# A change to a kernel

A Trainium2 kernel in raw Bass. Each change is traced through the code before it is run; then its result is given, and at the end why.

## The inputs

The reference program's inputs, by name, type and shape:

~~~text
x: float32 [8, 256, 512]
ctx_2048: float32 [8, 256, 512]
L0_xattn_gamma: float32 []
L0_ffn_gate_up_packed: int32 [2816, 64]
L0_ffn_gate_up_scales: float16 [4, 2816]
L0_ffn_down_packed: int32 [512, 176]
L0_ffn_down_scales: float16 [11, 512]
L1_xattn_Wq: float32 [512, 512]
L1_xattn_bq: float32 [512]
L1_xattn_Wkv: float32 [512, 1024]
L1_xattn_bkv: float32 [1024]
L1_xattn_Wp: float32 [512, 512]
L1_xattn_bp: float32 [512]
L1_ffn_w1: float32 [2048, 512]
L1_ffn_b1: float32 [2048]
L1_ffn_w2: float32 [512, 2048]
L1_ffn_b2: float32 [512]
~~~

## The kernel

This version passes the check below. Parts that the changes do not touch are left out, as marked.

~~~python
from contextlib import ExitStack
import concourse.bass as bass
from concourse import mybir
F32 = mybir.dt.float32
F16 = mybir.dt.float16
# ... lines 6 to 11 stand in the diff
P = 128
B, SEQ, DM = 8, 256, 512
TOK = B * SEQ
NT = TOK // P
CH = DM // P
D0 = 32
HT = P // D0
H1, D1 = 16, 32
FI = 1408
FG = FI // P
FF = 2048
FC = FF // P
TC = 512
NTC = TOK // TC
TPC = TC // P
WS = 8
WP = FF * DM // P // WS
LN_EPS = 1e-5
RMS_EPS = 1e-6
Q_EPS = 1e-8
ROUND = 1.5 * 2.0 ** 23
SIGN_AND_VALUE = 0x81C00000 - 2 ** 32
# ... lines 34 to 39 stand in the diff
class Counter:
    def __init__(self, eng, sem, base=0):
        self.eng, self.sem, self.base, self.n = eng, sem, base, 0
    def count(self, ins):
        ins.then_inc(self.sem, 1)
        self.n += 1
        return self.base + self.n
    def link(self, ins):
        self.eng.wait_ge(self.sem, self.count(ins))
def wait(eng, sem, n):
    if not isinstance(n, int) or n > 0:
        eng.wait_ge(sem, n)
def wait_before(eng, sem, n, passed):
    wait(eng, sem, n)
# ... lines 54 to 59 left out
def newton(v, own, ve, y, t):
    own.link(v.tensor_tensor(t, y, y, ALU.mult))
    own.link(v.tensor_tensor(t, t, ve, ALU.mult))
    own.link(v.tensor_scalar(t, t, -0.5, 1.5, ALU.mult, ALU.add))
    own.link(v.tensor_tensor(y, y, t, ALU.mult))
def inverse_root(v, own, ve, y, t):
    own.link(v.tensor_scalar(y.bitcast(I32), ve.bitcast(I32), 1, None, ALU.logical_shift_right))
    own.link(v.tensor_scalar(y.bitcast(I32), y.bitcast(I32), -1.0, ROOT_GUESS, ALU.mult, ALU.add))
    for _ in range(3):
        newton(v, own, ve, y, t)
def normaliser(v, own, env):
# ... lines 71 to 74 left out
    own.link(v.tensor_scalar(ve[:, :], mv[:, :, 1], LN_EPS, None, ALU.add))
    inverse_root(v, own, ve[:, :], rstd[:, :], tmp[:, :])
def build(nc, x_in, ctx_in, ctxT_in, gamma_in, gu_in, gus_in, dn_in, dns_in, wq_in, bq_in, wkv_in,
          bkv_in, wp_in, bp_in, w1_in, b1_in, w2_in, b2_in, out):
    with ExitStack() as ctx:
        def sb(name, shape, dt):
            return ctx.enter_context(nc.sbuf_tensor(name, shape, dt))
# ... lines 82 to 91 left out
        env["part"], env["shift"] = sb("part", [P, 1], I32), sb("shift", [P, 1], I32)
        constants(env, gamma_in)
        ffn = ctx.enter_context(ExitStack())
        env["raw_gu"] = ffn.enter_context(nc.sbuf_tensor("raw_gu", [P, CH, 2 * FI], I32))
        env["w_gu"] = ffn.enter_context(nc.sbuf_tensor("w_gu", [P, CH, 2 * FI], F16))
# ... lines 97 to 100 left out
        env["KT"] = sb("KT", [P, H1, TOK], BF16)
# ... lines 102 to 107 left out
            env["V"] = asb("V", [P, H1, NT, D1], BF16)
# ... lines 109 to 111 left out
            env["q_scale"] = asb("q_scale", [P, NT * H1], F32)
            queries(env, wq_in, bq_in)
            env["e_sum"] = asb("e_sum", [P, NT * H1 * 2], F32)
# ... lines 115 to 117 left out
def constants(env, gamma_in):
    nc, gamma = env["nc"], env["gamma"]
    with ExitStack() as ctx:
# ... lines 121 to 124 left out
        block = ctx.enter_context(nc.Block())
        @block.vector
        def _(v):
            v.wait_ge(numbered, 1)
            v.tensor_scalar(shift[:, :], part[:, :], 7, 2, ALU.bitwise_and,
                            ALU.logical_shift_left).then_inc(numbered, 1)
            v.wait_ge(numbered, 2)
            v.tensor_scalar(shift[:, :], shift[:, :], 28, None, ALU.bitwise_xor)
        @block.sync
        def _(sp):
            sp.dma_start(gamma[:, :], gamma_in.partition_broadcast(P)).then_inc(g_loaded, 16)
            sp.wait_ge(g_loaded, 16)
        @block.gpsimd
        def _(pool):
            pool.iota(part[:, :], pattern=[[0, 1]], base=0, channel_multiplier=1).then_inc(numbered, 1)
            pool.memset(env["ones_f"][:, :], 1.0)
            pool.memset(env["id_f"][:, :], 0.0).then_inc(blank, 1)
            pool.memset(env["id_b"][:, :], 0.0).then_inc(blank, 1)
            pool.wait_ge(blank, 2)
            for m in (env["id_f"], env["id_b"]):
                pool.affine_select(out=m[:, :], in_=m[:, :], compare_op=ALU.not_equal, fill=1.0, base=0,
                                   pattern=[[-1, P]], channel_multiplier=1)
def mix_rows(env, x_in, ctx_in, ctxT_in, gu_in):
# ... lines 148 to 150 left out
    NU = HT * LC
    with ExitStack() as ctx:
        def sb(name, shape, dt):
            return ctx.enter_context(nc.sbuf_tensor(name, shape, dt))
        def pb(name, shape, dt):
            return ctx.enter_context(nc.psum_tensor(name, shape, dt))
        def sem(name):
            return ctx.enter_context(nc.semaphore(name))
# ... lines 159 to 179 left out
        prob = sb("prob", [P, 4, DM], F32)
        weighed = [sb(f"weighed{i}", [P, DM], F32) for i in range(2)]
        e_sums = [sb(f"e_sums{i}", [P, DM], F32) for i in range(2)]
        rinv = sb("rinv", [P, DM], F32)
        psS = [pb(f"psS{i}", [P, DM], F32) for i in range(2)]
        psT = [pb(f"psT{i}", [P, DM], F32) for i in range(2)]
        psO = [pb(f"psO{i}", [P, DM], F32) for i in range(2)]
        psM = pb("psM", [3, NU, P], BF16)
# ... lines 188 to 195 left out
        scored, maxed = sem("m_scored"), sem("m_maxed")
        parts_ready, turned, mrow_ready = sem("m_parts"), sem("m_turned"), sem("m_mrow")
        tscored, exped, pv_done = sem("m_tscored"), sem("m_exped"), sem("m_pv_done")
        o_read, inverted, mixed_s, added = sem("m_o_read"), sem("m_inverted"), sem("m_mixed"), sem("m_added")
        block = ctx.enter_context(nc.Block())
# ... lines 201 to 203 left out
        def _(sp):
# ... lines 205 to 235 left out
        def _(pool):
# ... lines 237 to 249 left out
            def keys(j, b):
# ... lines 251 to 254 left out
            def finish(j, b):
                pool.wait_ge(inverted, HT * (j + 1))
                pool.tensor_tensor(weighed[b][:, :], weighed[b][:, :], rinv[:, :], ALU.mult).then_inc(mixed_s, 1)
                wait_before(pool, mixed_s, j + 1, pool_passed)
                xt = flat(x_sb[:, :, :])[:, bass.ds(j * DM, DM)]
                pool.tensor_tensor(xt, xt, weighed[b][:, :], ALU.add).then_inc(added, 1)
# ... lines 261 to 273 left out
        def _(act):
            def roots(j):
# ... lines 276 to 278 left out
                act.activation(ys[:, :], lnv[:, :], ACT.Exp, scale=-0.5).then_inc(ys_ready, 1)
            def exp(j, n):
# ... lines 281 to 283 left out
                act.activation(prob[:, n % 4, :], psT[n % 2][:, :], ACT.Exp,
                               scale=float(D0) ** -0.5).then_inc(exped, 1)
            def high_keys(j, b):
                act.wait_ge(c_in_s[b], 32 * (j - b) + 64)
                wait(act, k_sub_ready, j)
                act.activation(k_hi[:, :, :], cs[b][:, :, :], ACT.Copy).then_inc(k_own, 1)
            def mask_keys(j):
                act.wait_ge(k_own, j + 1)
                wait(act, k_ready, j)
                act.activation(k_sub[:, :, :], k_hi[:, :, :], ACT.Copy, scale=k_lo[:, :]).then_inc(k_sub_ready, 1)
            def collect(j, b, h):
# ... lines 295 to 298 left out
                act.activation(weighed[b][h * D0:(h + 1) * D0, :], psO[h % 2][h * D0:(h + 1) * D0, :],
                               ACT.Copy, scale=gamma[h * D0:(h + 1) * D0, :]).then_inc(o_read, 1)
                act.activation(e_sums[b][h * D0:(h + 1) * D0, :], psO[h % 2][other:other + D0, :],
                               ACT.Copy).then_inc(o_read, 1)
# ... lines 303 to 327 left out
        def _(v):
# ... lines 329 to 430 left out
        def _(pe):
            def score(j, b, n):
                h, c = n // LC, n % LC
                g = NU * j + n
                if n == 0:
                    pe.wait_ge(q_ready, j + 1)
                    pe.wait_ge(k_ready, j + 1)
                wait(pe, maxed, g - 1)
                pe.matmul(psS[n % 2][:, :], qs[b][:, h, c * P:(c + 1) * P], ks[b][:, h, :],
                          start=True, stop=True).then_inc(scored, 1)
# ... lines 441 to 451 left out
            def weigh(j, b, n):
                h, c = n // LC, n % LC
                if n == 0:
                    pe.wait_ge(v_in_s[b], 32 * (j - b) + 64)
                pe.wait_ge(exped, NU * j + n + 1)
                if c == 0:
                    wait(pe, o_read, 2 * (HT * j + h - 1))
                pe.matmul(psO[h % 2][:, :], vs[b][:, c, h, :], prob[:, n % 4, :],
                          start=(c == 0), stop=(c == LC - 1)).then_inc(pv_done, 1)
# ... lines 461 to 493 left out
def gated_ffn(env, gus_in, dn_in, dns_in):
    nc, x_sb, id_f, mv, rstd = (env[n] for n in ("nc", "x_sb", "id_f", "mv", "rstd"))
    with ExitStack() as ctx:
        def sb(name, shape, dt):
            return ctx.enter_context(nc.sbuf_tensor(name, shape, dt))
        def pb(name, shape, dt):
            return ctx.enter_context(nc.psum_tensor(name, shape, dt))
        def sem(name):
            return ctx.enter_context(nc.semaphore(name))
# ... lines 503 to 513 left out
        junk = sb("g_junk", [P, DM], BF16)
# ... lines 515 to 523 left out
        block = ctx.enter_context(nc.Block())
# ... lines 525 to 531 left out
        def _(sp):
            sp.dma_start(gu_half[:, :, :], gus_in).then_inc(scales_loaded, 16)
            sp.dma_start(raw_dn[:, :, :], dn_in.rearrange("(g p) n -> p g n", p=P)).then_inc(dn_loaded, 16)
            sp.dma_start(flat(dn_scale[:, :, :]), dns_in.partition_broadcast(P)).then_inc(dn_loaded, 16)
        @block.gpsimd
        def _(pool):
            def turn(t, last=False):
                for p in range(FG):
                    m = FG * t + p
                    for i in SIDES:
                        a, b = part_sum[0][i][p % 3], part_sum[1][i][p % 3]
                        pool.wait_ge(folded, 4 * m + 2 * i + 2)
                        pool.tensor_tensor(a[:, :], a[:, :], b[:, :], ALU.add).then_inc(totalled, 1)
            over_chunks(pool, turn)
        @block.vector
        def _(v):
            def normalise(t, k):
                wait(v, turned, TPC * t - TPC + 1 + k)
                at = t * TPC + k
                v.tensor_scalar(xn[k][:, :], flat(x_sb[:, :, :])[:, bass.ds(at * DM, DM)],
                                flat(mv[:, :, :])[:, bass.ds(2 * at, 1)], rstd[:, bass.ds(at, 1)],
                                ALU.subtract, ALU.mult).then_inc(xn_ready, 1)
# ... lines 554 to 558 left out
            def unpack_down():
# ... lines 560 to 565 left out
                v.scalar_tensor_tensor(out=words.bitcast(F32), in0=words.bitcast(F32), scalar=2.0 ** 126,
                                       in1=flat(dn_scale[:, :, :]), op0=ALU.mult,
                                       op1=ALU.mult).then_inc(dn_steps, 1)
            def hidden(t, p):
# ... lines 570 to 573 left out
                v.tensor_tensor(hT[:, p, :], part_sum[0][0][p % 3][:, :], part_sum[0][1][p % 3][:, :],
                                ALU.mult).then_inc(h_ready, 1)
# ... lines 576 to 580 left out
            def finish(t, k):
                xt = flat(x_sb[:, :, :])[:, bass.ds((t * TPC + k) * DM, DM)]
                v.scalar_tensor_tensor(out=xt, in0=y[k][:, :], scalar=root[:, k:k + 1], in1=xt,
                                       op0=ALU.mult, op1=ALU.add).then_inc(added, 1)
            def after(t, k):
                at = t * TPC + k
                wait_before(v, added, at + 1, dve_passed)
                v.bn_stats(flat(env["stats"][:, :, :])[:, bass.ds(at * 6, 6)],
                           flat(x_sb[:, :, :])[:, bass.ds(at * DM, DM)]).then_inc(after_s, 1)
            def turn(t, first=False, last=False):
                for p in range(FG):
                    n = 2 * (FG * t + p)
                    for i in SIDES:
                        for g in (2, 3):
# ... lines 595 to 597 left out
                            v.scalar_tensor_tensor(out=acc[:, :], in0=psG[g][:, :],
                                                   scalar=gu_scale[:, i * FG + p, g:g + 1], in1=acc[:, :],
                                                   op0=ALU.mult, op1=ALU.add).then_inc(folded, 1)
# ... lines 601 to 634 left out
        def _(act):
            def high_part(t, k):
                act.wait_ge(turned, TPC * t + k + 1)
                if k == 0:
                    wait(act, grouped, 2 * CH * FG * t)
                act.activation(xT[0][:, :, k * P:(k + 1) * P], psX[k % 2][:, :, :],
                               ACT.Copy).then_inc(hi_ready, 1)
# ... lines 642 to 645 left out
            def turn(t, last=False):
                for p in range(FG):
# ... lines 648 to 650 left out
                    for i in SIDES:
                        for g in (0, 1):
                            act.wait_ge(grouped, CH * (n + i) + g + 1)
                            act.activation(part_sum[g][i][p % 3][:, :], psG[g][:, :], ACT.Copy,
                                           scale=gu_scale[:, i * FG + p, g:g + 1]).then_inc(scaled, 1)
# ... lines 656 to 658 left out
                for k in range(TPC):
# ... lines 660 to 662 left out
                    act.activation(y[k][:, :], psY[k % 2][:, :], ACT.Copy).then_inc(squared, 1)
                    wait(act, squared, 2 * (TPC * t + k))
                    act.activation(junk[:, :], psY[k % 2][:, :], ACT.Square,
                                   accum_out=square[:, k:k + 1]).then_inc(squared, 1)
# ... lines 667 to 674 left out
        def _(pe):
            def transpose(t, k):
# ... lines 677 to 680 left out
                last.then_inc(turned, 1)
            def turn(t, first=False, last=False):
# ... lines 683 to 695 left out
                for k in range(TPC):
                    wait(pe, squared, 2 * (TPC * t + k - 1))
                    for f in range(FG):
                        mm = pe.matmul(psY[k % 2][:, :], hT[:, f, k * P:(k + 1) * P], w_dn[:, f, :],
                                       start=(f == 0), stop=(f == FG - 1))
                    mm.then_inc(y_done, 1)
# ... lines 702 to 710 left out
def keys_values(env, ctxT_in, wkv_in, bkv_in):
    nc, KT, V, v_scale, id_f, id_b = (env[n] for n in ("nc", "KT", "V", "v_scale", "id_f", "id_b"))
    with ExitStack() as ctx:
        def sb(name, shape, dt):
            return ctx.enter_context(nc.sbuf_tensor(name, shape, dt))
        def pb(name, shape, dt):
            return ctx.enter_context(nc.psum_tensor(name, shape, dt))
        def sem(name):
            return ctx.enter_context(nc.semaphore(name))
        w = sb("k_w", [P, CH, 2 * DM], F32)
        bias = sb("k_bias", [P, 2 * DM], F32)
# ... lines 722 to 726 left out
        parts = [sb(f"k_parts{i}", [P, H1, 4, D1], BF16) for i in range(2)]
        scale, inv = sb("k_scale", [P, H1], F32), sb("k_inv", [P, H1], F32)
# ... lines 729 to 734 left out
        psK = pb("k_psK", [P, DM], F32)
        psV = pb("k_psV", [P, DM], F32)
        psT = [pb(f"k_psT{i}", [P, H1, P], BF16) for i in range(2)]
        psA = pb("k_psA", [P, CH, P], F32)
# ... lines 739 to 742 left out
        sp_passed, act_passed, dve_passed = (sem(f"k_{n}_passed") for n in ("sp", "act", "dve"))
        (k_done, v_done, k_read, v_read, khat_ready, hi_ready, parts_ready, turned, kt_ready,
         own_s, abs_ready, abs_turned, diag_ready, spread, v_ready) = (sem(f"k_{n}") for n in (
             "k_done", "v_done", "k_read", "v_read", "khat_s", "hi", "parts_s", "turned", "kt",
             "own", "abs", "abs_turned", "diag_s", "spread", "v_s"))
        block = ctx.enter_context(nc.Block())
        heads = (P, H1, D1)
        @block.sync
        def _(sp):
            def fetch(t, b):
                wait_before(sp, v_done, t - 1, sp_passed)
                src = ctxT_in[:, bass.ds(t * P, P)].rearrange("(c p) n -> p c n", p=P)
                sp.dma_start(cT[b][:, :, :], src).then_inc(c_in[b], 16)
            fetch(0, 0)
            sp.dma_start(w[:, :, 0:DM], wkv_in[:, 0:DM].rearrange("(c p) n -> p c n", p=P)).then_inc(w_in, 16)
            sp.dma_start(w[:, :, DM:], wkv_in[:, DM:].rearrange("(c p) n -> p c n", p=P)).then_inc(wv_in, 16)
            sp.dma_start(bias[:, :], bkv_in.partition_broadcast(P)).then_inc(b_in, 16)
            fetch(1, 1)
            in_pairs(sp, fetch, 2, NT)
        @block.gpsimd
        def _(pool):
            for b in range(2):
                pool.memset(parts[b][:, :, 3, :], 0.0).then_inc(blank, 1)
            pool.wait_ge(row_ready, 1)
            for t in range(1, NT, 2):
                pool.tensor_tensor(vf[:, t, :], vf[:, t, :], inv_row[:, :], ALU.mult).then_inc(pool_scaled, 1)
        @block.scalar
# ... lines 770 to 776 stand in the diff
                    wait_before(act, abs_ready, t, act_passed)
                act.activation(size[b][:, :], flat(vf[:, :, :])[:, bass.ds(t * DM, DM)],
                               ACT.Abs).then_inc(v_sized, 1)
                act.wait_ge(khat_ready, t + 1)
                wait(act, turned, t - 1)
                act.activation(parts[b][:, :, 0, :], khat[:, :].rearrange("p (h d) -> p h d", d=D1),
                               ACT.Copy).then_inc(hi_ready, 1)
                if before:
                    store(t - 1, 1 - b)
            act.wait_ge(blank, 2)
            turn(0, 0, before=False)
            turn(1, 1)
            in_pairs(act, turn, 2, NT)
            store(NT - 1, 1)
        @block.vector
        def _(v):
            def turn(t, b):
                own = Counter(v, own_s, 8 * t)
                v.wait_ge(k_done, t + 1)
                v.tensor_tensor(k[:, :], psK[:, :], bias[:, 0:DM], ALU.add).then_inc(k_read, 1)
                wait_before(v, v_done, t + 1, dve_passed)
                vt = flat(vf[:, :, :])[:, bass.ds(t * DM, DM)]
                v.tensor_tensor(vt, psV[:, :], bias[:, DM:], ALU.add).then_inc(v_read, 1)
                k3, n3, h3, r3 = (m[:, :].rearrange("p (h d) -> p h d", d=D1) for m in (k, kn, khat, rest))
                v.wait_ge(k_read, t + 1)
                own.link(v.tensor_reduce(scale[:, :], k3, AX.X, ALU.max, apply_absolute_value=True))
                own.link(v.tensor_scalar(scale[:, :], scale[:, :], 1.0 / 127.0, Q_EPS, ALU.mult, ALU.max))
                own.link(v.reciprocal(inv[:, :], scale[:, :]))
                own.link(v.tensor_tensor(n3, k3, inv[:, :].unsqueeze(2).to_broadcast(heads), ALU.mult))
                own.link(v.tensor_scalar(kn[:, :], kn[:, :], ROUND, ROUND, ALU.add, ALU.subtract))
                v.tensor_tensor(h3, n3, scale[:, :].unsqueeze(2).to_broadcast(heads),
                                ALU.mult).then_inc(khat_ready, 1)
# ... lines 809 to 825 left out
            own.link(v.reduce_max(v_scale[:, :], psA[:, :, :], AX.X))
            own.link(v.tensor_scalar(v_scale[:, :], v_scale[:, :], 1.0 / 127.0, Q_EPS, ALU.mult, ALU.max))
            own.link(v.reciprocal(v_inv[:, :], v_scale[:, :]))
            for c in range(CH):
                v.tensor_scalar(diag[:, c, :], id_f[:, :], v_inv[:, c:c + 1], None,
                                ALU.mult).then_inc(diag_ready, 1)
# ... lines 832 to 834 left out
            for t in range(NT):
                if t % 2 == 0:
                    own.link(v.tensor_tensor(vf[:, t, :], vf[:, t, :], inv_row[:, :], ALU.mult))
                else:
                    v.wait_ge(pool_scaled, t // 2 + 1)
                v.tensor_scalar(V[:, :, t, :], vf[:, t, :].rearrange("p (h d) -> p h d", d=D1), ROUND,
                                ROUND, ALU.add, ALU.subtract).then_inc(v_ready, 1)
        @block.tensor
        def _(pe):
            def multiply(t, b, first=False):
                pe.wait_ge(c_in[b], 8 * (t - b) + 16)
                wait(pe, k_read, t)
                for c in range(CH):
                    mm = pe.matmul(psK[:, :], cT[b][:, c, :], w[:, c, 0:DM], start=(c == 0), stop=(c == CH - 1))
                mm.then_inc(k_done, 1)
# ... lines 850 to 852 left out
                for c in range(CH):
                    mm = pe.matmul(psV[:, :], cT[b][:, c, :], w[:, c, DM:], start=(c == 0), stop=(c == CH - 1))
                mm.then_inc(v_done, 1)
            def transpose(t, b):
                pe.wait_ge(parts_ready, t + 1)
                wait(pe, kt_ready, t - 1)
# ... lines 859 to 861 left out
                tr.then_inc(turned, 1)
# ... lines 863 to 876 left out
            for c in range(CH):
                mm = pe.matmul(psA[:, c, :], env["ones_f"][:, :], diag[:, c, :], start=True, stop=True)
            mm.then_inc(spread, 1)
def queries(env, wq_in, bq_in):
    nc, x_sb, mv, rstd, QO, q_scale, id_f, id_b = (env[n] for n in (
        "nc", "x_sb", "mv", "rstd", "QO", "q_scale", "id_f", "id_b"))
    with ExitStack() as ctx:
        def sb(name, shape, dt):
            return ctx.enter_context(nc.sbuf_tensor(name, shape, dt))
        def pb(name, shape, dt):
            return ctx.enter_context(nc.psum_tensor(name, shape, dt))
        def sem(name):
            return ctx.enter_context(nc.semaphore(name))
        w = sb("q_w", [P, CH, DM], F32)
        bias = sb("q_bias", [P, DM], F32)
# ... lines 892 to 895 left out
        scale, inv = sb("q_sc", [P, H1], F32), sb("q_inv", [P, H1], F32)
        psX = [pb(f"q_psX{i}", [P, CH, P], F32) for i in range(2)]
        psQ = [pb(f"q_psQ{i}", [P, DM], F32) for i in range(2)]
        psT = [pb(f"q_psT{i}", [P, H1, P], BF16) for i in range(2)]
        w_in, blank = sem("q_w_in"), sem("q_blank")
        act_passed, dve_passed = sem("q_act_passed"), sem("q_dve_passed")
        (xn_ready, turned, xT_ready, q_done, own_s, copied, rows_turned, stored) = (
            sem(f"q_{n}") for n in ("xn", "turned", "xT", "done", "own", "copied", "rows", "stored"))
        block = ctx.enter_context(nc.Block())
        heads = (P, H1, D1)
        @block.sync
        def _(sp):
            sp.dma_start(w[:, :, :], wq_in.rearrange("(c p) n -> p c n", p=P)).then_inc(w_in, 16)
            sp.dma_start(bias[:, :], bq_in.partition_broadcast(P)).then_inc(w_in, 16)
        @block.gpsimd
        def _(pool):
            for b in range(2):
                pool.memset(copies[b][:, :, 3, :], 0.0).then_inc(blank, 1)
        @block.vector
        def _(v):
            def normalise(t, b):
                if not isinstance(t, int) or t >= 2:
                    wait_before(v, turned, t - 1, dve_passed)
                v.tensor_scalar(xn[b][:, :], flat(x_sb[:, :, :])[:, bass.ds(t * DM, DM)],
                                flat(mv[:, :, :])[:, bass.ds(2 * t, 1)], rstd[:, bass.ds(t, 1)],
                                ALU.subtract, ALU.mult).then_inc(xn_ready, 1)
            def turn(t, b, more=True):
# ... lines 923 to 936 left out
                v.tensor_scalar(copies[b][:, :, 0:3, :], q3.unsqueeze(2).to_broadcast((P, H1, 3, D1)),
                                ROUND, ROUND, ALU.add, ALU.subtract).then_inc(copied, 1)
# ... lines 939 to 949 left out
        def _(act):
            def transposed(t, b):
                act.wait_ge(turned, t + 1)
                wait(act, q_done, t - 1)
                act.activation(xT[b][:, :, :], psX[b][:, :, :], ACT.Copy).then_inc(xT_ready, 1)
            def store(t, b):
                wait_before(act, rows_turned, t + 1, act_passed)
                act.activation(flat(QO[:, :, :])[:, bass.ds(t * H1 * P, H1 * P)], flat(psT[b][:, :, :]),
                               ACT.Copy).then_inc(stored, 1)
            def turn(t, b):
                transposed(t + 2, b)
                store(t, b)
            transposed(0, 0)
            transposed(1, 1)
            turn(0, 0)
            turn(1, 1)
            in_pairs(act, turn, 2, NT - 2)
            store(NT - 2, 0)
            store(NT - 1, 1)
        @block.tensor
        def _(pe):
            def transpose(t, b):
# ... lines 972 to 975 left out
                tr.then_inc(turned, 1)
            def multiply(t, b):
                pe.wait_ge(xT_ready, t + 1)
                wait(pe, own_s, 7 * (t - 2) + 1)
                for c in range(CH):
                    mm = pe.matmul(psQ[b][:, :], xT[b][:, c, :], w[:, c, :], start=(c == 0), stop=(c == CH - 1))
                mm.then_inc(q_done, 1)
            def rows(t, b):
                pe.wait_ge(copied, t + 1)
                wait(pe, stored, t - 1)
                for h in range(H1):
                    tr = pe.transpose(psT[b][:, h, :], copies[b][:, h, :, :].rearrange("p a b -> p (a b)"),
# ... lines 988 to 991 left out
                if more:
                    transpose(t + 2, b)
                rows(t, b)
            pe.wait_ge(w_in, 32)
            pe.wait_ge(blank, 2)
            transpose(0, 0)
            transpose(1, 1)
            multiply(0, 0)
            turn(0, 0)
            turn(1, 1)
            in_pairs(pe, turn, 2, NT - 2)
            turn(NT - 2, 0, more=False)
            rows(NT - 1, 1)
# ... lines 1005 to 1015 stand in the diff
            return ctx.enter_context(nc.sbuf_tensor(name, shape, dt))
        def pb(name, shape, dt):
# ... lines 1018 to 1051 stand in the diff
                for c in range(HK // 512):
# ... lines 1053 to 1108 stand in the diff
        def sb(name, shape, dt):
            return ctx.enter_context(nc.sbuf_tensor(name, shape, dt))
        def pb(name, shape, dt):
            return ctx.enter_context(nc.psum_tensor(name, shape, dt))
        def sem(name):
            return ctx.enter_context(nc.semaphore(name))
        w, bias = sb("p_w", [P, CH, DM], F32), sb("p_bias", [P, DM], F32)
        inv = sb("p_inv", [P, NT * H1], F32)
        o = [sb(f"p_o{i}", [P, DM], F32) for i in range(2)]
        oT = [sb(f"p_oT{i}", [P, CH, P], F32) for i in range(2)]
        psX = [pb(f"p_psX{i}", [P, CH, P], F32) for i in range(2)]
        psY = [pb(f"p_psY{i}", [P, DM], F32) for i in range(2)]
        junk = sb("p_junk", [P, WP], BF16)
        w_loaded, w_summed = sem("p_w_loaded"), sem("p_w_summed")
        w_in, own_s, biased, o_ready, turned, oT_ready, y_done, added = (
            sem(f"p_{n}") for n in ("w_in", "own", "biased", "o_ready", "turned", "oT_ready", "y_done", "added"))
        words = flat(env["KT"][:, :, :]).bitcast(F32)
        act_passed = sem("p_act_passed")
        dve_passed, after_s, norm_own = sem("p_dve_passed"), sem("p_after"), sem("p_norm_own")
        block = ctx.enter_context(nc.Block())
        Of = QO[:, :, :].rearrange("p t n -> p (t n)").bitcast(F32)
        OW = P // 2
        @block.sync
        def _(sp):
            sp.dma_start(w[:, :, :], wp_in.rearrange("(c p) n -> p c n", p=P)).then_inc(w_in, 16)
            sp.dma_start(bias[:, :], bp_in.partition_broadcast(P)).then_inc(w_in, 16)
            for raw, w_dram in zip(env["w_raw"], (w1_in, w2_in)):
                sp.dma_start(raw.rearrange("p (c n) -> p c n", n=w_dram.shape[1]),
                             w_dram.rearrange("(c p) n -> p c n", p=P)).then_inc(w_loaded, 16)
        @block.vector
        def _(v):
            def divide(t, b):
                if not isinstance(t, int) or t >= 2:
                    wait_before(v, turned, t - 1, dve_passed)
                src = Of[:, bass.ds(t * H1 * OW, DM)].rearrange("p (h d) -> p h d", d=D1)
                v.tensor_tensor(o[b][:, :].rearrange("p (h d) -> p h d", d=D1), src,
                                inv[:, bass.ds(t * H1, H1)].unsqueeze(2).to_broadcast((P, H1, D1)),
                                ALU.mult).then_inc(o_ready, 1)
            def turn(t, b, more=True):
                xt = flat(x_sb[:, :, :])[:, bass.ds(t * DM, DM)]
                v.tensor_tensor(xt, xt, bias[:, :], ALU.add).then_inc(biased, 1)
                if more:
                    divide(t + 2, b)
                v.wait_ge(biased, t + 1)
                v.wait_ge(y_done, t + 1)
                v.tensor_tensor(xt, xt, psY[b][:, :], ALU.add).then_inc(added, 1)
                wait_before(v, added, t + 1, dve_passed)
                v.bn_stats(flat(env["stats"][:, :, :])[:, bass.ds(t * 6, 6)], xt).then_inc(after_s, 1)
            own = Counter(v, own_s)
            halves = e_sum[:, :].rearrange("p (n k) -> p n k", k=2)
            own.link(v.tensor_tensor(inv[:, :], halves[:, :, 0], halves[:, :, 1], ALU.add))
            own.link(v.tensor_scalar(inv[:, :], inv[:, :], SUBNORMAL, None, ALU.mult))
# ... lines 1161 to 1172 left out
        def _(act):
            def scaled(t, b):
                act.wait_ge(turned, t + 1)
                wait(act, y_done, t - 1)
                for c in range(CH):
                    act.activation(oT[b][:, c, :], psX[b][:, c, :], ACT.Copy,
                                   scale=v_scale[:, c:c + 1]).then_inc(oT_ready, 1)
            def scaled_and_sum(t, b):
                scaled(t, b)
                for i in range(2):
                    at = 2 * (t - NT // 2) + i
                    if not isinstance(at, int) or at > 0:
                        wait_before(act, w_summed, at, act_passed)
                    act.activation(junk[:, :], words[:, bass.ds(at * WP, WP)], ACT.Abs,
                                   accum_out=env["w_sums"][:, bass.ds(at, 1)]).then_inc(w_summed, 1)
            scaled(0, 0)
            scaled(1, 1)
            in_pairs(act, scaled, 2, NT // 2)
            act.wait_ge(w_loaded, 32)
            scaled_and_sum(NT // 2, 0)
            scaled_and_sum(NT // 2 + 1, 1)
            in_pairs(act, scaled_and_sum, NT // 2 + 2, NT)
        @block.tensor
        def _(pe):
            def transpose(t, b):
                pe.wait_ge(o_ready, t + 1)
                wait(pe, oT_ready, CH * (t - 1))
                for c in range(CH):
                    tr = pe.transpose(psX[b][:, c, :], o[b][:, c * P:(c + 1) * P], id_f[:, :])
                tr.then_inc(turned, 1)
            def multiply(t, b):
                pe.wait_ge(oT_ready, CH * (t + 1))
                wait(pe, added, t - 1)
                for c in range(CH):
                    mm = pe.matmul(psY[b][:, :], oT[b][:, c, :], w[:, c, :], start=(c == 0), stop=(c == CH - 1))
                mm.then_inc(y_done, 1)
            def turn(t, b):
                multiply(t, b)
                transpose(t + 2, b)
            pe.wait_ge(w_in, 32)
            transpose(0, 0)
            transpose(1, 1)
            turn(0, 0)
            turn(1, 1)
            in_pairs(pe, turn, 2, NT - 2)
            multiply(NT - 2, 0)
            multiply(NT - 1, 1)
def ternary_ffn(env, b1_in, b2_in, out):
    nc, x_sb, id_f, mv, rstd = env["nc"], env["x_sb"], env["id_f"], env["mv"], env["rstd"]
    with ExitStack() as ctx:
        def sb(name, shape, dt):
            return ctx.enter_context(nc.sbuf_tensor(name, shape, dt))
        def pb(name, shape, dt):
            return ctx.enter_context(nc.psum_tensor(name, shape, dt))
        def sem(name):
            return ctx.enter_context(nc.semaphore(name))
        w1q = sb("t_w1q", [P, CH, FF], F16)
        w2q = sb("t_w2q", [P, FC, DM], F16)
        sums, scale, inv = (sb(f"t_{n}", [P, 2], F32) for n in ("sums", "scale", "inv"))
# ... lines 1232 to 1243 left out
        (xn_ready, turned, hi_ready, xT_ready, upped, h_ready, h_hi, h_split, y_done, biased, added) = (
            sem(f"t_{n}") for n in ("xn", "turned", "xhi", "xT", "upped", "h", "h_hi", "h_split", "y_done",
                                    "biased", "added"))
        block = ctx.enter_context(nc.Block())
# ... lines 1248 to 1253 left out
        def _(sp):
            sp.dma_start(b1[:, :], b1_in).then_inc(b_in, 16)
            sp.dma_start(b2[:, :], b2_in.partition_broadcast(P)).then_inc(b_in, 16)
            def store(j):
                wait_before(sp, added, j + 1, sp_passed)
                sp.dma_start(out[bass.ds(j * P, P), :],
                             flat(x_sb[:, :, :])[:, bass.ds(j * DM, DM)]).then_inc(out_s, 16)
            with sp.Fori(0, NT) as j:
                store(j)
            sp.wait_ge(out_s, 16 * NT)
        @block.vector
        def _(v):
            def normalise(t):
                for k in range(TPC):
                    wait(v, turned, TPC * t - TPC + 1 + k)
                    at = t * TPC + k
                    v.tensor_scalar(xn[k][:, :], flat(x_sb[:, :, :])[:, bass.ds(at * DM, DM)],
                                    flat(mv[:, :, :])[:, bass.ds(2 * at, 1)], rstd[:, bass.ds(at, 1)],
                                    ALU.subtract, ALU.mult).then_inc(xn_ready, 1)
            def scales():
                v.reduce_sum(sums[:, :], env["w_sums"][:, :].rearrange("p (w s) -> p w s", s=WS),
                             AX.X).then_inc(summed, 1)
# ... lines 1276 to 1290 left out
            def turn(t, first=False, last=False):
# ... lines 1292 to 1306 left out
                for k in range(TPC):
                    xt = flat(x_sb[:, :, :])[:, bass.ds((t * TPC + k) * DM, DM)]
                    v.tensor_tensor(xt, xt, b2[:, :], ALU.add).then_inc(biased, 1)
                for k in range(TPC):
                    xt = flat(x_sb[:, :, :])[:, bass.ds((t * TPC + k) * DM, DM)]
                    v.wait_ge(biased, TPC * t + k + 1)
                    v.wait_ge(y_done, TPC * t + k + 1)
                    v.tensor_tensor(xt, psY[k % 2][:, :], xt, ALU.add).then_inc(added, 1)
# ... lines 1315 to 1325 left out
        def _(act):
            def high_parts(t):
                for k in range(TPC):
                    act.wait_ge(turned, TPC * t + k + 1)
                    if k == 0:
                        wait(act, upped, FC * t)
                    act.activation(xT[0][:, :, k * P:(k + 1) * P], psX[k % 2][:, :, :],
                                   ACT.Copy).then_inc(hi_ready, 1)
            def turn(t, last=False):
                for p in range(FC):
                    act.wait_ge(upped, FC * t + p + 1)
                    wait(act, h_split, FC * t + p - 1)
                    act.activation(h[p % 2][:, :], psH[p % 2][:, :], ACT.Gelu,
                                   bias=b1[:, p:p + 1]).then_inc(h_ready, 1)
                if not last:
                    high_parts(t + 1)
            act.wait_ge(b_in, 32)
            high_parts(0)
            over_chunks(act, turn)
        @block.tensor
        def _(pe):
            def transpose(t):
                for k in range(TPC):
# ... lines 1349 to 1352 left out
                    tr.then_inc(turned, 1)
            def turn(t, first=False, last=False):
                pe.wait_ge(xT_ready, TPC * (t + 1))
                for p in range(FC):
                    wait(pe, h_ready, FC * t + p - 1)
                    for c in range(CH):
                        for i in range(2):
                            mm = pe.matmul(psH[p % 2][:, :], w1q[:, c, p * P:(p + 1) * P], xT[i][:, c, :],
                                           start=(c == 0 and i == 0), stop=(c == CH - 1 and i == 1))
                    mm.then_inc(upped, 1)
# ... lines 1363 to 1367 left out
                for k in range(TPC):
                    wait(pe, added, TPC * t + k - 1)
                    for f in range(FC):
                        for i in range(2):
                            mm = pe.matmul(psY[k % 2][:, :], hT[i][:, f, k * P:(k + 1) * P], w2q[:, f, :],
# ... lines 1373 to 1420 left out
~~~

## The check

Each version is built for the chip and then run in the instruction-level simulator with its race detector on. The run must end, and the outputs must be finite and agree with the reference within bounds. A version can fail by a data race, a semaphore race, a deadlock, NaN or inf, wrong values, a read of memory that it has not written, or a refusal by the build. The simulator fills memory that was never written with NaN and refuses most reads of bytes that still belong to an earlier tile.

## Change 1, to the kernel above

~~~diff
--- before.py
+++ after.py
@@ -6,6 +6,7 @@
 BF16 = mybir.dt.bfloat16
 I16 = mybir.dt.int16
 I32 = mybir.dt.int32
+U8 = mybir.dt.uint8
 ALU = mybir.AluOpType
 ACT = mybir.ActivationFunctionType
 AX = mybir.AxisListType
@@ -34,6 +35,7 @@
 ROOT_GUESS = float(0x5F3759DF)
 LN255 = 5.541263545158426
 SUBNORMAL = 2.0 ** -24
+LOW_BYTES = 0x00FF00FF
 LOG_SET = "natural_log_exp_and_others"
 def flat(ap):
     return ap.rearrange("p a b -> p (a b)")
@@ -770,7 +772,8 @@
         def _(act):
             def store(t, b):
                 wait_before(act, turned, t + 1, act_passed)
-                act.activation(KT[:, :, bass.ds(t * P, P)], psT[b][:, :, :], ACT.Copy).then_inc(kt_ready, 1)
+                act.activation(KT[:, :, bass.ds((t - b) * P + b, P, 2)], psT[b][:, :, :],
+                               ACT.Copy).then_inc(kt_ready, 1)
             def turn(t, b, before=True):
                 wait_before(act, v_read, t + 1, act_passed)
                 if not isinstance(t, int):
@@ -1005,11 +1008,11 @@
 def attend(env):
     nc, KT, V, QO, q_scale, e_sum = (env[n] for n in ("nc", "KT", "V", "QO", "q_scale", "e_sum"))
     HK = TOK // 2
-    KC = HK // P
+    KC = TOK // (2 * P)
     N = NT * H1
-    G = 2 * N
-    NS, NP, NTR = 3, 4, 6
-    LAG = 6
+    PIECES = TOK // 512
+    NM, NS, NP, NW, NV, NB = 3, 2, 3, 3, 3, 4
+    AHEAD, LAG = 2, 4
     OW = P // 2
     with ExitStack() as ctx:
         def sb(name, shape, dt):
@@ -1018,34 +1021,50 @@
             return ctx.enter_context(nc.psum_tensor(name, shape, dt))
         def sem(name):
             return ctx.enter_context(nc.semaphore(name))
-        prob = [sb(f"a_prob{i}", [P, HK], I16) for i in range(NP)]
-        probT = [sb(f"a_probT{i}", [P, KC, P], I16) for i in range(NTR)]
+        prob = [sb(f"a_prob{i}", [P, TOK], U8) for i in range(NP)]
+        pairs = [sb(f"a_pairs{i}", [P, KC, P], I16) for i in range(NW)]
+        wide = [sb(f"a_wide{i}", [P, 2, KC, P], I16) for i in range(NV)]
         less = sb("a_less", [P, N], F32)
-        junk = [sb(f"a_junk{k}", [P, HK], BF16) for k in range(2)]
-        low = [sb(f"a_low{i}", [P, 2], F32) for i in range(3)]
-        bias = [sb(f"a_bias{i}", [P, 1], F32) for i in range(3)]
+        tops = [sb(f"a_tops{i}", [P, PIECES], F32) for i in range(NB)]
+        two = [sb(f"a_two{i}", [P, 1], F32) for i in range(NB)]
+        top = [sb(f"a_top{i}", [P, 1], F32) for i in range(NB)]
+        bias = [sb(f"a_bias{i}", [P, 1], F32) for i in range(NB)]
+        psM = [pb(f"a_psM{i}", [P, 512], F32) for i in range(NM)]
         psS = [pb(f"a_psS{i}", [P, HK], F32) for i in range(NS)]
-        psO = [pb(f"a_psO{i}", [P, DM], F32) for i in range(2)]
-        scored, lowest, biased, exped = (sem(f"a_{n}") for n in ("scored", "lowest", "biased", "exped"))
-        turned = [sem(f"a_turned{i}") for i in range(NTR)]
-        weighed, o_read, negated = sem("a_weighed"), sem("a_o_read"), sem("a_negated")
+        psO = pb("a_psO", [P, DM], F32)
+        shown, topped, halved, found, biased, scored, exped = (sem(f"a_{n}") for n in (
+            "shown", "topped", "halved", "found", "biased", "scored", "exped"))
+        turned = [sem(f"a_turned{i}") for i in range(NW)]
+        evens, odds, weighed, o_read, negated = (sem(f"a_{n}") for n in ("evens", "odds", "weighed", "o_read",
+                                                                         "negated"))
         block = ctx.enter_context(nc.Block())
         KTf, QOf = flat(KT[:, :, :]), flat(QO[:, :, :])
         Of = QOf.bitcast(F32)
-        def landed(g):
-            return turned[g % NTR], 16 * (g // NTR + 1)
+        def landed(i):
+            return turned[i % NW], 32 * (i // NW + 1)
         @block.sync
         def _(sp):
-            for g in range(G):
-                sp.wait_ge(exped, g + 1)
-                if g >= NTR:
-                    sp.wait_ge(weighed, g - NTR + 1)
-                sp.dma_start_transpose(probT[g % NTR][:, :, :].bitcast(F16),
-                                       prob[g % NP][:, :].bitcast(F16)).then_inc(turned[g % NTR], 16)
+            for i in range(N):
+                for k in range(2):
+                    sp.wait_ge(exped, 2 * i + k + 1)
+                    if k == 0 and i >= NW:
+                        sp.wait_ge(evens, i - NW + 1)
+                        sp.wait_ge(odds, i - NW + 1)
+                    half = slice(k * KC // 2, (k + 1) * KC // 2)
+                    sp.dma_start_transpose(pairs[i % NW][:, half, :].bitcast(F16),
+                                           prob[i % NP][:, k * HK:(k + 1) * HK].bitcast(F16)).then_inc(
+                                               turned[i % NW], 16)
         @block.tensor
         def _(pe):
-            def score(g):
-                i, k = g // 2, g % 2
+            def show(i, c):
+                n = PIECES * i + c
+                if n >= NM:
+                    pe.wait_ge(topped, n - NM + 1)
+                keys = (i % H1) * TOK + c * 512
+                pe.matmul(psM[n % NM][:, :], QOf[:, i * P:(i + 1) * P], KTf[:, keys:keys + 512],
+                          start=True, stop=True).then_inc(shown, 1)
+            def score(i, k):
+                g = 2 * i + k
                 if g >= NS:
                     pe.wait_ge(exped, g - NS + 1)
                 keys = (i % H1) * TOK + k * HK
@@ -1053,56 +1072,100 @@
                     mm = pe.matmul(psS[g % NS][:, c * 512:(c + 1) * 512], QOf[:, i * P:(i + 1) * P],
                                    KTf[:, keys + c * 512:keys + (c + 1) * 512], start=True, stop=True)
                 mm.then_inc(scored, 1)
-            def weigh(g):
-                i, k = g // 2, g % 2
+            def weigh(i, parity):
                 t, h = i // H1, i % H1
-                if h == 0 and k == 0 and t >= 2:
-                    pe.wait_ge(o_read, t - 1)
-                pe.wait_ge(*landed(g))
+                if parity == 0:
+                    if h == 0 and t:
+                        pe.wait_ge(o_read, t)
+                    pe.wait_ge(evens, i + 1)
+                else:
+                    pe.wait_ge(odds, i + 1)
                 for c in range(KC):
-                    mm = pe.matmul(psO[t % 2][:, h * D1:(h + 1) * D1], probT[g % NTR][:, c, :].bitcast(F16),
-                                   V[:, h, k * KC + c, :], start=(k == 0 and c == 0),
-                                   stop=(k == 1 and c == KC - 1))
-                mm.then_inc(weighed, 1)
-            for g in range(G + LAG):
-                if g < G:
-                    score(g)
-                if g >= LAG:
-                    weigh(g - LAG)
+                    mm = pe.matmul(psO[:, h * D1:(h + 1) * D1], wide[i % NV][:, parity, c, :].bitcast(F16),
+                                   V[:, h, 2 * c + parity, :], start=(parity == 0 and c == 0),
+                                   stop=(parity == 1 and c == KC - 1))
+                if parity:
+                    mm.then_inc(weighed, 1)
+            for i in range(AHEAD):
+                for c in range(PIECES):
+                    show(i, c)
+            for i in range(N + LAG):
+                for k in range(2):
+                    if i + AHEAD < N:
+                        show(i + AHEAD, 2 * k)
+                        show(i + AHEAD, 2 * k + 1)
+                    if i < N:
+                        score(i, k)
+                    if i >= LAG:
+                        weigh(i - LAG, k)
         @block.vector
         def _(v):
-            def least(g):
-                i, k = g // 2, g % 2
-                v.wait_ge(scored, g + 1)
-                v.tensor_scalar(junk[k][:, :], psS[g % NS][:, :], less[:, i:i + 1], None, ALU.mult, ALU.min,
-                                accum_out=low[i % 3][:, k:k + 1]).then_inc(lowest, 1)
+            def greatest(i, c):
+                n = PIECES * i + c
+                v.wait_ge(shown, n + 1)
+                if c == 0 and i >= NB:
+                    v.wait_ge(found, i - NB + 1)
+                v.reduce_max(tops[i % NB][:, c:c + 1], psM[n % NM][:, :], AX.X).then_inc(topped, 1)
+            def even_keys(i):
+                v.wait_ge(*landed(i))
+                if i >= NV:
+                    v.wait_ge(weighed, i - NV + 1)
+                v.tensor_scalar(wide[i % NV][:, 0, :, :].bitcast(I32), pairs[i % NW][:, :, :].bitcast(I32),
+                                LOW_BYTES, None, ALU.bitwise_and).then_inc(evens, 1)
+            def odd_keys(i):
+                v.tensor_scalar(wide[i % NV][:, 1, :, :].bitcast(I32), pairs[i % NW][:, :, :].bitcast(I32),
+                                8, LOW_BYTES, ALU.logical_shift_right, ALU.bitwise_and).then_inc(odds, 1)
+            def keep(t):
+                v.wait_ge(weighed, H1 * (t + 1))
+                v.tensor_copy(Of[:, t * H1 * OW:t * H1 * OW + DM], psO[:, :]).then_inc(o_read, 1)
+            v.tensor_scalar(less[:, :], q_scale[:, :], -1.0, None, ALU.mult).then_inc(negated, 1)
+            for i in range(AHEAD):
+                for c in range(PIECES):
+                    greatest(i, c)
+            for i in range(N + LAG):
+                for k in range(2):
+                    if i + AHEAD < N:
+                        greatest(i + AHEAD, 2 * k)
+                        if k == 0 and i >= LAG + H1 and (i - LAG) % H1 == 0:
+                            keep((i - LAG) // H1 - 1)
+                        greatest(i + AHEAD, 2 * k + 1)
+                    if 2 <= i < N + 2:
+                        if k == 0:
+                            even_keys(i - 2)
+                        else:
+                            odd_keys(i - 2)
+            keep(NT - 1)
+        @block.gpsimd
+        def _(pool):
             def offset(i):
-                v.wait_ge(lowest, 2 * i + 2)
-                v.tensor_scalar(bias[i % 3][:, :], low[i % 3][:, 0:1], low[i % 3][:, 1:2], LN255, ALU.min,
-                                ALU.add).then_inc(biased, 1)
-            def keep(t):
-                v.wait_ge(weighed, 2 * H1 * (t + 1))
-                v.tensor_copy(Of[:, t * H1 * OW:t * H1 * OW + DM], psO[t % 2][:, :]).then_inc(o_read, 1)
-            v.tensor_scalar(less[:, :], q_scale[:, :], -1.0, None, ALU.mult).then_inc(negated, 1)
-            v.wait_ge(negated, 1)
+                u = i % NB
+                pool.wait_ge(topped, PIECES * (i + 1))
+                pool.tensor_scalar(two[u][:, :], tops[u][:, 0:1], tops[u][:, 1:2], tops[u][:, 2:3], ALU.max,
+                                   ALU.max).then_inc(halved, 1)
+                pool.wait_ge(halved, i + 1)
+                pool.tensor_scalar(top[u][:, :], two[u][:, :], tops[u][:, 3:4], None, ALU.max).then_inc(found, 1)
+                pool.wait_ge(found, i + 1)
+                if i >= NB:
+                    pool.wait_ge(exped, 2 * (i - NB + 1))
+                pool.tensor_scalar(bias[u][:, :], top[u][:, :], less[:, i:i + 1], LN255, ALU.mult,
+                                   ALU.add).then_inc(biased, 1)
+            pool.wait_ge(negated, 1)
             for i in range(N):
-                least(2 * i)
-                least(2 * i + 1)
                 offset(i)
-                if i % H1 == 6 and i > H1:
-                    keep(i // H1 - 1)
-            keep(NT - 1)
         @block.scalar
         def _(act):
             nc.scalar.preload_act_table_set(LOG_SET)
-            for g in range(G):
-                i, k = g // 2, g % 2
-                if k == 0:
-                    act.wait_ge(biased, i + 1)
-                if g >= NP:
-                    act.wait_ge(*landed(g - NP))
-                act.activation(prob[g % NP][:, :], psS[g % NS][:, :], ACT.Exp, scale=q_scale[:, i:i + 1],
-                               bias=bias[i % 3][:, :], accum_out=e_sum[:, g:g + 1]).then_inc(exped, 1)
+            for i in range(N):
+                for k in range(2):
+                    g = 2 * i + k
+                    act.wait_ge(scored, g + 1)
+                    if k == 0:
+                        act.wait_ge(biased, i + 1)
+                        if i >= NP:
+                            act.wait_ge(*landed(i - NP))
+                    act.activation(prob[i % NP][:, k * HK:(k + 1) * HK], psS[g % NS][:, :], ACT.Exp,
+                                   scale=q_scale[:, i:i + 1], bias=bias[i % NB][:, :],
+                                   accum_out=e_sum[:, g:g + 1]).then_inc(exped, 1)
 def project(env, wp_in, bp_in, w1_in, w2_in):
     nc, x_sb, QO, e_sum, v_scale, id_f = (env[n] for n in ("nc", "x_sb", "QO", "e_sum", "v_scale", "id_f"))
     with ExitStack() as ctx:
~~~

### Trace

1. The hunks in order.
   - Names: `U8` and `LOW_BYTES = 0x00FF00FF` are added.
   - `keys_values` `store`: the `KT` column slice changes from `bass.ds(t * P, P)` to `bass.ds((t - b) * P + b, P, 2)`.
   - `attend` constants: KC=8, PIECES=4, NM=3, NS=2, NP=NW=NV=3, NB=4, AHEAD=2, LAG=4; N = 256.
   - Buffers: `prob` becomes U8 [P,2048]; `pairs`, `wide`, `tops`, `two` and `top` are new; `probT`, `junk` and `low` go; `psM` is new and `psO` is now single.
   - SP: two transposes per i on `turned[i % 3]`.
   - PE: `show` is new, and `score` and `weigh` are re-indexed.
   - DVE: `greatest`, `even_keys`, `odd_keys`, `keep`. Pool: `offset`. ACT: exp into bytes.

2. Space. PSUM: `psM` takes 3 banks, `psS` 2 × 4096 bytes = 4 banks, `psO` 1 bank, so 8 of 8, each name on whole banks. SBUF per partition: the old large buffers were 8192 + 12288 + 4096 = 24576; the new ones are 6144 + 6144 + 12288 = 24576. The small tiles grow from 36 to 112 bytes. Growth is negligible.

3. Does the interleaved `KT` still match `V`? Tile t with parity b writes columns (t-b)·128 + b + 2p. For t=0: 0,2,…,254. For t=1: 1,3,…,255. For t=15: 1793 to 2047, the last column of 2048. All columns are written once, so nothing stays NaN. The bf16 steps are element-aligned. `t - b` on a loop value already appears in `8 * (t - b) + 16`. Whether the helper bounds a stepped slice by its last element or by start + 256 (2049 for b=1) is not on the page; the addressed elements stay inside.

4. Byte path. `prob` byte 2w is the even tile and byte 2w+1 the odd tile, with w = 128c + p. Half k is 1024 bytes, or 512 two-byte words, giving 4 chunks into `pairs[:, half]`, with half = 0..4 then 4..8. After transposition, `pairs[p, c, q]` holds the word for tiles 2c and 2c+1. A 32-bit view holds two queries: AND with 0x00FF00FF leaves the low byte of each; shift by 8 then AND leaves the high byte. `weigh` uses `V[:, h, 2 * c + parity, :]`, which agrees. The sign of a shifted int32 does not matter, because the mask drops bits 24 to 31. The Trainium skill states that logical operations on Vector are exact on the raw lane and immediates are raw patterns there, so no fp32 rounding occurs. A byte 0..255 zero-extended and read as F16 is value·2^-24, which matches `SUBNORMAL`.

5. Value range. The old bias was min(−q·s) + LN255; the new one is max(s)·(−q) + LN255, equal for a positive scale. `show` covers keys 0..2047 in four pieces of 512. The largest exponential is 255 within a few hundred ULP, about 255.01, below 255.5. `e_sum[:, g]` keeps columns 2i and 2i+1, which `halves` adds.

6. Operand legality. Pool reads `tops`, `two`, `top` and `less`, all SBUF; both pointer scalars are F32. DVE `reduce_max` takes one PSUM input and writes SBUF. The transposes see F16 from SP, SBUF destination, 128 partitions, slices at multiples of 1024 bytes. Matmul outputs are at most 512 F32. The F16 stationary against BF16 `V` pairing is unchanged.

7. Two DMAs share `turned[i % 3]`: can a wait pass early? The waits are for 32·(i//3+1), both DMAs complete. Round i+3 starts only after `sp.wait_ge(evens, i - NW + 1)`, that is `even_keys` of i, which itself waited for `landed`. ACT's own wait on `landed(i - NP)` precedes the exp whose `exped` releases the DMA of i. No count mixes rounds. All transposes are on one SP stream, so the crossbar hazard between streams does not arise.

8. Reuse of large buffers. `prob[i%3]`: ACT waits for `landed(i-3)` at k=0, covering both halves; DMA k=0 reads bytes 0..1023 while ACT writes 1024..2047. `pairs`: SP waits for both evens and odds of i-3. `wide`: `even_keys` waits for `weighed` i-2, meaning `weigh(i-3, 1)` ended; `odd_keys` follows on the same queue behind that wait, and behind `landed(i)`.

9. PSUM reuse. `show` n waits for topped n-2, so reduction n-3 is complete; for n=3 that is topped 1. `score` g waits for exped g-1, so exp g-2 is complete. `psO`: `keep(t)` waits for weighed 16(t+1); `weigh(16(t+1), 0)` waits for o_read t+1. So PE and DVE never meet in that bank. One head's group closes before the next head's `start`, and the matmuls between write other banks, so clearing written-bits harms no open group.

10. Small tiles on Pool. `two` to `top` waits on `halved`; `top` to `bias` waits on `found`. `tops`: `greatest(i,0)` waits for found i-3, so offset(i-4) has read all four columns. `bias[u]`: exped 2(i-3) covers both exps of i-4. `top[u]` has no direct wait against the bias read four trips earlier. Topped 4(i+1) implies `show(i,3)`, which PE issues after `score(i-2,0)` has waited for exped 2i-5; that covers exp(i-3,0), which waited for biased i-2. Hence bias(i-4) is complete. `less` is ordered by `negated`.

11. Deadlock, first trips. PE shows 0..7, DVE reduces 0..7, Pool makes bias 0 and 1. Trip 0: show(2,0), show(2,1), score(0,0), show(2,2), show(2,3), score(0,1). DVE reduces them; ACT runs exp on scored 1, biased 1. DVE trip 2 waits for landed(0), which needs exped 2 from trip 0. No backward dependency.

12. Middle trip i=20. DVE does greatest(22,0), then `keep(0)` waiting for weighed 16, from PE trip 19. That `weigh(15,1)` needs odds 16, DVE trip 17. PE trip 20 reaches `weigh(16,0)` after show(22,1), which needs topped 87 = greatest(21,2), already past. `even_keys(18)` needs weighed 16, also trip 19. No cycle.

13. Last trips. keep(14) runs at i=244, where i+2=246 < 256. `even_keys(255)` runs at i=257; `weigh(255)` at PE trip 259; `keep(15)` follows on weighed 256. Could `keep(t)` overwrite queries still needed? It writes bf16 columns 2048t..2048t+1023, heads 0..7 of tile t, whose shows and scores precede weighed 16(t+1). Closed by that wait.

14. No fault was found. The riskiest new access is the reuse of `pairs` and `prob` around two transposes on one semaphore, closed by `32 * (i // NW + 1)` with the waits on `evens` and `odds`. Residual doubt lies in the builder's treatment of the stepped slice and the U8 activation output. The forecast is a pass.

Verdict before the run: it passes the check (chance of passing: 80 in 100).

### Result

The version produced NaN or inf.

~~~text
NonfiniteError: a_prob0 has 25 nan elements, 0.03814697265625%
~~~

## Trying a fix

The message counts 25 NaN in `a_prob0`; 25 at 0.03814697265625% makes 65536 elements, which is 128 partitions of 512 two-byte words: one half of `prob[0]` as the transpose reads it. `prob` holds bytes up to 255, and `.bitcast(F16)` on the source joins an even key's byte (low) with an odd key's byte (high). A high byte of 124 to 127 or 252 to 255 sets all five F16 exponent bits, so a nonzero mantissa makes it NaN. Before the change each two-byte word held one value up to 255, a finite F16 subnormal. The change packed the words but kept the F16 view. The repair has to move the words as integers, both ends `I16`; `wide` keeps its F16 view, since masking leaves 0 to 255 there.

~~~diff
--- before.py
+++ after.py
@@ -1052,6 +1052,6 @@
                         sp.wait_ge(odds, i - NW + 1)
                     half = slice(k * KC // 2, (k + 1) * KC // 2)
-                    sp.dma_start_transpose(pairs[i % NW][:, half, :].bitcast(F16),
-                                           prob[i % NP][:, k * HK:(k + 1) * HK].bitcast(F16)).then_inc(
+                    sp.dma_start_transpose(pairs[i % NW][:, half, :],
+                                           prob[i % NP][:, k * HK:(k + 1) * HK].bitcast(I16)).then_inc(
                                                turned[i % NW], 16)
         @block.tensor
~~~

An `I16` word has no NaN or infinite pattern, so any pair of bytes can be read. Both ends stay two bytes wide, so shapes, counts, waits and space are unchanged, and `pairs` is already `I16`. The main risk is a refusal of an integer dtype by the transpose: the Trainium skill's page on DMA lists bf16 and fp16 for the ucode path. A later fault in values may also have been hidden. A pass remains more likely. Chance of passing: 75 in 100.

The patched version passed the check.

The run confirms that `sp.dma_start_transpose` accepts `I16` at both ends and that the check finds no second fault behind the NaN. The refusal that the forecast feared did not come. The patch quiets the check: the same bytes reach `pairs` under the same waits, and only the type of the views differs. It gives up no overlap and no part of the change. The patched version was not run on a chip.

## Why change 1 failed

The rule is that a finiteness check judges memory under the type by which an access declares it, not by the values that the program means. A half-precision word with all five exponent bits set is NaN unless its mantissa is zero. Under an integer type no pattern is NaN.

Before the change the high byte of every word was zero, and that alone kept the F16 view harmless. In both versions `bias` places each row's maximum near 255. Now an odd key's byte is the high byte of its word, and one of 252 to 255, or of 124 to 127, sets those bits.

The Trainium skill describes the crossbar as reordering data, and `LOW_BYTES` masks the words before any matmul. Only the checker therefore objects; a chip is likely unharmed (not run).

The trace in hindsight. Step 6 went wrong: "The transposes see F16 from SP" was taken as a matter of legality only, and the values under that type were never looked at. Step 4 had the needed layout, "`prob` byte 2w is the even tile and byte 2w+1 the odd tile", but worked out the F16 reading only for the masked bytes in `wide`, not for the packed pair that `sp.dma_start_transpose` reads first.

The diff showed the difference: the removed `prob` was I16, one value to a word, the new one is U8, two values to a word, and the `.bitcast(F16)` stayed. The check names "NaN or inf" as a failure of its own.

Step 14 put its doubt on the stepped slice and the U8 output; the patched version keeps both and passes. The deciding counts of steps 7, 8 and 9, on the shared semaphore, the large buffers and the PSUM banks, hold.

To carry over. When a change packs values into words that a DMA or another access still declares as a floating type, work out which packed patterns have all exponent bits set, at that first read and not only after the bytes are masked apart.
